# A change to a kernel

A Trainium2 kernel in Tile. Each change is traced through the code before it is run; then its result is given, and at the end why.

## The inputs

From the reference program:

~~~python
kernel_name = 'mk_seq_preln_d1_jaxref_r4_b75da5'
~~~

The reference program's inputs, by name, type and shape:

~~~text
L0_attn_x: float32 [4, 2048, 256]
L0_attn_Wq: float32 [256, 256]
L0_attn_bq: float32 [256]
L0_attn_Wk: float32 [256, 256]
L0_attn_bk: float32 [256]
L0_attn_Wv: float32 [256, 256]
L0_attn_bv: float32 [256]
L0_attn_Wo: float32 [256, 256]
L0_attn_bo: float32 [256]
L0_attn_prior_lambda: float32 []
L0_ffn_wqkv: float32 [2, 256, 1536]
L0_ffn_q_scale: float32 [2, 64]
L0_ffn_k_scale: float32 [2, 64]
L0_ffn_wo: float32 [2, 512, 256]
L0_ffn_ln_g: float32 [2, 256]
L0_ffn_ln_b: float32 [2, 256]
L0_ffn_w1: float32 [2, 256, 1364]
L0_ffn_b1: float32 [2, 1364]
L0_ffn_w2: float32 [2, 682, 256]
L0_ffn_b2: float32 [2, 256]
~~~

## The kernel

This version passes the check below. Parts that the changes do not touch are left out, as marked.

~~~python
from contextlib import ExitStack
from functools import partial
import numpy as np
import concourse.bass as bass
import concourse.tile as tile
from concourse import mybir
from concourse._compat import with_exitstack
F32 = mybir.dt.float32
F32R = mybir.dt.float32r
BF16 = mybir.dt.bfloat16
AF = mybir.ActivationFunctionType
ALU = mybir.AluOpType
AX = mybir.AxisListType
PSUM = bass.MemoryType.PSUM
DRAM = bass.MemoryType.DRAM
P = 128
SHIFT = (0, 112), (112, P - 1)
D = 256
B, N = 4, 2048
NC = N // P
QT = 512
NQT = N // QT
# ... lines 23 to 34 stand in the diff
WIDE = QT
SECOND, TURN = 21, 8
PART, FULLS, MORE, P1 = 2, 4, 2, 3
Q_BUFS, V_BUFS = 6, NC + 2
LOWEST = -3.0e38
DEPTH, LH, LD = 2, 8, 64
INNER = LH * LD
HID = 682
FULL = HID // P
TAIL = HID - FULL * P
TB = 64
NB = 2 * FULL + 1
# ... lines 47 to 81 left out
C_MASK, C_ID = 0, 3 * P
# ... lines 83 to 87 left out
    for at in (0, 2 * P):
# ... lines 89 to 99 left out
def rotary_tables():
    half = np.arange(0, LD, 2, dtype=np.float32)
# ... lines 102 to 104 left out
    base = (half + np.float32(0.4 * LD)) / np.float32(1.4 * LD)
    power = (t - np.float32(N // 2)) / np.float32(P // 2)
# ... lines 107 to 109 left out
    return np.ascontiguousarray(out.reshape(NC, P, 4, LD // 2).transpose(1, 0, 2, 3))
class Timetable:
    def __init__(self):
        self.runs = {}
        self.slot = 0
    def put(self, slot, piece):
        self.runs.setdefault(slot, []).append(piece)
    def add(self, gen, start, stride=1):
        def piece():
            if next(gen, self) is not self:
                self.put(self.slot + stride, piece)
        self.put(start, piece)
    def run(self, until=None):
        while self.runs and (until is None or self.slot < until):
            for piece in self.runs.pop(self.slot, []):
                piece()
            self.slot += 1
@with_exitstack
def encoder_kernel(
    ctx: ExitStack,
# ... lines 130 to 149 left out
):
    nc = tc.nc
    batches = x.shape[0]
    cp = ctx.enter_context(tc.tile_pool(name="const", bufs=1))
    small = ctx.enter_context(tc.tile_pool(name="small", bufs=4))
    dp = ctx.enter_context(tc.tile_pool(name="dram", bufs=1, space=DRAM))
# ... lines 156 to 158 left out
    ident = cst[:, C_ID : C_ID + P]
    nhalf = cp.tile([P, 16], F32, tag="nhalf", name="nhalf")
    nc.gpsimd.memset(nhalf, -0.5)
    lw, b1s, b2s, tables = [], [], [], []
    for l in range(DEPTH):
        w = {key: [P, 2, 2 * INNER] for key in "qkv"}
        w["wo"] = [P, 2, 4 * D]
        w["w1"] = [P, 2, 2 * NB * P]
        w["w2"] = [P, 2, (FULL + 1) * D]
        lw.append({key: dp.tile(v, F32, tag=f"{key}{l}", name=f"{key}{l}") for key, v in w.items()})
# ... lines 169 to 190 stand in the diff
            return wp.tile([P, width], F32, tag="s", name=f"s_{name}")
        def store(s, dst, at, name):
            width = s.shape[1]
            h = wp.tile([P, width], F32R, tag="h", name=f"h_{name}", bufs=1)
            low = wp.tile([P, width], F32R, tag="l", name=f"l_{name}", bufs=1)
            tc.keep_in_program_order(nc.scalar.copy(h, s))
            tc.keep_in_program_order(
                nc.gpsimd.tensor_tensor(low, s, h.bitcast(F32), ALU.subtract)
            )
            yield
            load(dst[:, 0, at : at + width], h.bitcast(F32))
            load(dst[:, 1, at : at + width], low.bitcast(F32))
        for l in range(DEPTH):
            w = lw[l]
            b1 = b1s[l]
# ... lines 206 to 211 left out
            with nc.allow_non_contiguous_dma(reason="bias by partition"):
                load(lb[:, 0], l_g[l].rearrange("(k p) -> p k", p=P))
                load(lb[:, 1], l_b[l].rearrange("(k p) -> p k", p=P))
                for i in range(2):
                    src = l_b1[l, i * HID : (i + 1) * HID]
# ... lines 217 to 244 left out
            half = LD // 2
            for c in range(0, NC, 2):
# ... lines 247 to 251 left out
                for i in (0, 2):
                    for h in range(2):
                        cols = slice(h * half, (h + 1) * half)
# ... lines 255 to 266 left out
            for k in range(2):
                rows = l_w1[l, k * P : (k + 1) * P, :]
                for at, n in ((0, 3), (3, 2), (FULL, 3), (FULL + 3, 2), (2 * FULL, 1)):
                    name = f"w1{l}{k}{at}"
                    s = staged(n * P, name)
                    if n > 1:
                        i, first = divmod(at, FULL)
                        first = i * HID + first * P
                        load(s, rows[:, first : first + n * P])
                    else:
                        nc.gpsimd.memset(s, 0.0)
# ... lines 278 to 289 stand in the diff
                    yield from store(s, w["w1"], (k * NB + at) * P, name)
                    yield
            for i in range(0, FULL + 1, 2):
                name = f"w2{l}{i}"
                s = staged(2 * D, name)
                n = min(2, FULL - i)
                load(
                    s[:, : n * D].rearrange("p (k f) -> p k f", f=D),
                    l_w2[l, i * P : (i + n) * P].rearrange("(k p) f -> p k f", p=P),
                )
                if n == 1:
                    nc.gpsimd.memset(s[:, D:], 0.0)
# ... lines 302 to 327 left out
    def dense(ps, lefts, rights, last=True, first=True):
# ... lines 329 to 336 left out
    def rows(t):
# ... lines 338 to 340 left out
    def kept(key):
        return [
            dp.tile([NC, P, D], F32, tag=f"{key}{b}", name=f"{key}{b}") for b in range(batches)
        ]
    x1s, fs = kept("x1"), [kept(f"f{l}") for l in range(DEPTH)]
    def attention():
        with ExitStack() as es:
            lp = es.enter_context(tc.tile_pool(name="lw", bufs=2))
            qp = es.enter_context(tc.tile_pool(name="ap", bufs=2))
            vp = es.enter_context(tc.tile_pool(name="av", bufs=1))
            ep = es.enter_context(tc.tile_pool(name="ae", bufs=8))
            kp = es.enter_context(tc.tile_pool(name="ak", bufs=1))
            op = es.enter_context(tc.tile_pool(name="ao", bufs=2))
            hp = es.enter_context(tc.tile_pool(name="ah", bufs=1))
            xp = es.enter_context(tc.tile_pool(name="ax", bufs=2))
            p1 = es.enter_context(tc.tile_pool(name="p1", bufs=P1, space=PSUM))
            p2 = es.enter_context(tc.tile_pool(name="p2", bufs=7 - P1, space=PSUM))
            pacc = es.enter_context(tc.tile_pool(name="pa", bufs=1, space=PSUM))
            def psum(name):
                return p2.tile([P, 512], F32, tag="ps", name=name)
# ... lines 361 to 374 left out
            def load_w(i):
                s = op.tile([P, 2, D], F32, tag="o", name=f"ws{i}")
# ... lines 377 to 379 left out
                nc.vector.scalar_tensor_tensor(
                    w[:, 1, i], s, scale, w[:, 0, i].bitcast(F32), ALU.mult, ALU.subtract
                )
            load_w(0)
            load_w(1)
            load_first(2)
            load_first(3)
# ... lines 387 to 402 stand in the diff
                ]
                for b in range(batches)
            ]
            stacks_d = [
# ... lines 407 to 420 stand in the diff
                    for _ in range(4):
                        yield
                mv = small.tile([P, 4, 2], F32, tag="mv4", name=f"mv_a{b}_{g}")
                for i in range(4):
                    st = small.tile([P, 1, 6], F32, tag="st1", name=f"st_a{b}_{g}_{i}")
                    nc.vector.bn_stats(st[:, 0, :], xt[:, i])
                    nc.vector.bn_aggr(mv[:, i, :], st)
                    yield
                var = small.tile([P, 4], F32, tag="var4", name=f"var_a{b}_{g}")
                rstd = small.tile([P, 4], F32, tag="rstd4", name=f"rstd_a{b}_{g}")
                nc.vector.tensor_scalar(var, mv[:, :, 1], EPS, None, ALU.add)
                nc.gpsimd.tensor_tensor(rstd, var, nhalf[:, :4], ALU.pow)
                neg = small.tile([P, 4], F32, tag="nmean", name=f"nmean_{b}_{g}")
                nc.vector.tensor_scalar(neg, mv[:, :, 0], -1.0, None, ALU.mult)
                eng = nc.gpsimd if b else nc.vector
                for i in range(4):
                    eng.tensor_scalar(
                        xt[:, i], xt[:, i], neg[:, i : i + 1], rstd[:, i : i + 1], ALU.add, ALU.mult
                    )
                yield
                if b:
                    yield
                    yield
                t = xts[b, g] = [
                    xp.tile([P, 2, QT], F32R, tag=f"xT{i}", name=f"xT{i}_{b}_{g}", bufs=XT_BUFS)
# ... lines 446 to 457 stand in the diff
            def store(queue, stack, cols, part, parts):
                for at, a in enumerate(parts):
                    queue.dma_start(
                        stack[:, at * HD : (at + 1) * HD, cols],
                        part[a],
                    )
            def f32r_parts(part, full, name):
                nc.gpsimd.tensor_copy(part[:, 0], full)
# ... lines 466 to 471 stand in the diff
                dense(
                    ps,
# ... lines 474 to 507 stand in the diff
                name = f"{b}_{m}_{i}"
                left, right = keys.pop((m, 2 * i)), keys.pop((m, 2 * i + 1))
                part = qp.tile([P, 2, QT], F32R, tag="part", name=f"partd_{name}", bufs=PART)
                nc.gpsimd.tensor_tensor(right, right, left, ALU.subtract)
                f32r_parts(part, right, name)
                yield
                store(
                    nc.gpsimd, stacks_d[b][m], slice(i * QT, (i + 1) * QT),
                    [part[:, a].bitcast(F32) for a in range(2)], K2,
                )
                yield
            def by_head(t):
                return t[:, : NH * VS].rearrange("p (h d) -> p h d", d=VS)
# ... lines 521 to 526 stand in the diff
                    dense(
                        ps[:, i * D : (i + 1) * D],
                        [[xT[a][:, k, tok] for a in range(2)] for k in range(2)],
                        [[w[:, a, 2, k, :] for a in range(2)] for k in range(2)],
                    )
                ts = []
                for i in range(2):
                    if b:
                        t = vp.tile([P, VW], F32, tag="vst", name=f"vst_{b}_{c + i}", bufs=2)
                    else:
                        t = vs[b, c + i] = vp.tile([P, VW], F32, tag="v", name=f"v_{b}_{c + i}", bufs=V_BUFS)
# ... lines 538 to 544 stand in the diff
                        ps[:, i * D : (i + 1) * D].rearrange("p (h d) -> p h d", d=HD),
                        bv_sb.rearrange("p (h d) -> p h d", d=HD),
                        ALU.add,
                    )
                    if b:
# ... lines 550 to 554 left out
            def projections(b, parts):
                for g in range(4):
                    if "first" in parts:
                        yield from normed(b, g)
                        for i in range(2):
                            yield from project_qk(b, i, 0, g)
                    if "second" in parts:
                        for i in range(2):
                            yield from project_qk(b, i, 1, g)
                    if "v" in parts:
                        for pair in range(2):
                            yield from project_v(b, g, pair)
                    if g % 2:
# ... lines 568 to 609 stand in the diff
                return lo - first, hi - first, lo - off, hi - off
            tops, negs = {}, {}
            def by_band(qc, kt):
                at = WIDE + kt * QT - qc * P
                first = WIDE - (REACH - 1)
                return wide[:, at : at + QT] if first - QT < at < first + BAND else None
            mores, pairs = {}, {}
            def chunk(u):
                return (u + TURN) % NC
            def apart(u, half):
                return any(by_band(chunk(u), 2 * half + i) is not None for i in range(2))
            def pair_of_products(u, right):
                h = u // NC
                if h not in tops:
# ... lines 624 to 637 stand in the diff
                qc, kt = chunk(u), 2 * half + right
                top = tops[u // NC][:, qc, kt : kt + 1]
                prior = by_band(qc, kt)
                if prior is None:
                    nc.vector.tensor_reduce(top, ps, AX.X, ALU.max)
                else:
                    nc.vector.tensor_tensor_reduce(
                        ps, ps, prior, 1.0, LOWEST, ALU.add, ALU.max, top
                    )
            def positive(u, half):
                more = mores[u, half] = ep.tile([P, QT], F32, tag="more", name=f"more_{u}_{half}", bufs=MORE)
                nc.scalar.activation(more, pairs.pop((u, 1, half)), AF.Relu)
            def both_max(u, half):
                ps, more = pairs.pop((u, 0, half)), mores.pop((u, half))
                nc.vector.tensor_tensor_reduce(
                    more, ps, more, 1.0, LOWEST, ALU.add, ALU.max,
# ... lines 654 to 690 stand in the diff
            def weigh(s):
                h, kc = divmod(s, NC)
                b, own = divmod(h, NH)
                if kc == 0:
                    accs[h] = pacc.tile([P, QT], F32, tag="acc", name=f"acc_{h}")
                acc = accs[h]
                for j in range(NQT):
                    nc.tensor.matmul(
# ... lines 699 to 704 stand in the diff
            o_all = {}
            def normalize(h):
                b, own = divmod(h, NH)
                if own == 0:
                    o_all[b] = hp.tile([P, NC, D], F32, tag="oall", name=f"oall{b}")
                o = outs.pop(h)
                ps = psum(f"ot_{h}")
                for i in range(4):
                    nc.tensor.transpose(
                        ps[:, i * P : (i + 1) * P], o[:, i * P : (i + 1) * P], ident
# ... lines 715 to 719 left out
                cols = slice(own * HD, (own + 1) * HD)
                o4 = o_all[b][:, :, cols].rearrange("p (j i) d -> p j i d", j=4)
                for j in range(4):
                    nc.vector.tensor_tensor(
                        o4[:, j], ps4[:, j, :, :HD], inv4[:, j].to_broadcast([P, 4, HD]), ALU.mult
                    )
            def residual(b):
                last = b == batches - 1
                queue = nc.sync if last else nc.gpsimd
                x1s_ = {}
                def fetch(g):
                    t = x1s_[g] = load_x(b, g, queue)
                    tc.keep_in_program_order(
                        nc.gpsimd.tensor_tensor(
# ... lines 734 to 764 stand in the diff
                        fetch(1)
                    elif not last and g:
                        fetch(g)
# ... lines 768 to 773 stand in the diff
                            dense(
                                ps[:, n * D : (n + 1) * D],
# ... lines 776 to 782 stand in the diff
                        )
                    queue.dma_start(group(x1s[b], g), x1)
                    mv = small.tile([P, 4, 2], F32, tag="mv4", name=f"mv_f{b}_{g}")
                    for i in range(4):
                        yield
                        st = small.tile([P, 1, 6], F32, tag="st1", name=f"st_f{b}_{g}_{i}")
                        nc.vector.bn_stats(st[:, 0, :], x1[:, i])
                        nc.vector.bn_aggr(mv[:, i, :], st)
                    var = small.tile([P, 4], F32, tag="var4", name=f"var_f{b}_{g}")
                    rstd = small.tile([P, 4], F32, tag="rstd4", name=f"rstd_f{b}_{g}")
                    nc.vector.tensor_scalar(var, mv[:, :, 1], EPS, None, ALU.add)
                    nc.gpsimd.tensor_tensor(rstd, var, nhalf[:, :4], ALU.pow)
                    neg = small.tile([P, 4], F32, tag="nmean", name=f"nmeanf_{b}_{g}")
# ... lines 796 to 813 left out
            for g in range(5):
# ... lines 815 to 819 left out
                for i in range(2 if g else 0):
                    for _ in project_qk(0, i, 0, g - 1):
                        pass
                if g in (2, 4):
                    for _ in differences(0, 0, g // 2 - 1):
# ... lines 825 to 831 stand in the diff
            bo_sb = hp.tile([P, D], F32, tag="bo", name="bo_sb")
            nc.sync.dma_start(bo_sb, bo.partition_broadcast(P))
            band = hp.tile([P, BAND], F32, tag="band", name="band")
            nc.sync.dma_start(band, consts[:, C_BAND:])
            nc.vector.tensor_scalar(band, band, lam_sb, None, ALU.mult)
            wide = hp.tile([P, 2 * QT + P], BF16, tag="wide", name="wide")
            first = WIDE - (REACH - 1)
            later(nc.gpsimd.memset(wide[:, :first], 0.0))
            later(nc.gpsimd.memset(wide[:, first + BAND :], 0.0))
            nc.vector.tensor_copy(wide[:, first : first + BAND], band)
            units = NH * NC
# ... lines 843 to 909 stand in the diff
            def pool(name, bufs, **kwargs):
                return es.enter_context(
                    tc.tile_pool(name=name, bufs=bufs, reuse_waits="tile", **kwargs)
                )
            w1p, tp, fp, wp, w2p = (
# ... lines 915 to 917 left out
            def psum(name):
                banks = pq if name.startswith("qkv_") else pp
                return banks.tile([P, 512], F32, tag="ps", name=name)
# ... lines 921 to 924 left out
            def load(l, keys):
                for key in keys:
                    src = lw[l][key]
# ... lines 928 to 935 left out
            def put(at, key, pieces):
                assert len(pieces) == len(AT[key]), key
                for slot, piece in zip(AT[key], pieces):
                    tt.put(at + slot, piece)
            def each(f, n):
                return [partial(f, i) for i in range(n)]
            def fetch(l, b, g):
# ... lines 943 to 947 left out
                first = 4 * g * P - 1
# ... lines 949 to 962 left out
            def project(at, l, b, c):
# ... lines 964 to 966 left out
                def start():
# ... lines 968 to 973 left out
                    for k in range(2):
                        src = shs[l, b, g][:, i, :] if k else fgs[l, b, g][:, i, :P]
# ... lines 976 to 992 left out
                def scale(i):
# ... lines 994 to 1000 left out
                    src = m["ps", i].rearrange("p (h d) -> p h d", h=LH)
# ... lines 1002 to 1094 left out
                def weights(pair):
                    for h in (2 * pair, 2 * pair + 1):
                        w = s["p"][:, h, :width]
                        nc.scalar.activation(
                            w, w, AF.Exp, bias=m["top"][:, h : h + 1],
                            scale=s["rn"][:, h : h + 1], accum_out=m["sums"][:, h : h + 1],
                        )
# ... lines 1102 to 1136 left out
                def weigh(half):
                    if half == 0:
                        m["po"] = psum(f"po_{name}").rearrange("p (a t) -> p a t", a=4)
                    for pair in (2 * half, 2 * half + 1):
                        for k in ks:
                            v = state[l, b, c if k == c % 2 else c - 1]["v"]
                            for par in range(2):
                                h = 2 * pair + par
                                nc.tensor.matmul(
                                    m["po"][par * LD : (par + 1) * LD, pair, :],
                                    v[:, h * LD : (h + 1) * LD],
                                    m["pT", pair][:, par, k, :],
                                    start=k == 0,
                                    stop=k == ks[-1],
                                )
# ... lines 1152 to 1168 left out
                def add():
                    own = fgs[l, b, c // 4][:, c % 4, :]
                    nc.vector.tensor_tensor(own, own, m["lo"], ALU.add)
                    state.pop((l, b, c - 1), None)
# ... lines 1173 to 1363 left out
def kernel(**inputs):
# ... lines 1365 to 1368 left out
    args = [
        nc.dram_tensor(f"in_{k}", v.shape, mybir.dt.from_np(v.dtype), kind="ExternalInput").ap()
        for k, v in arrays.items()
    ]
    args.append(nc.dram_tensor("out_0", (B, N, D), F32, kind="ExternalOutput").ap())
# ... lines 1374 to 1377 left out
~~~

## The check

Each version is built for the chip and then run in the instruction-level simulator with its race detector on. The run must end, and the outputs must be finite and agree with the reference within bounds. A version can fail by a data race, a semaphore race, a deadlock, NaN or inf, wrong values, a read of memory that it has not written, or a refusal by the build. The simulator fills memory that was never written with NaN and refuses most reads of bytes that still belong to an earlier tile. Tile gives a tile its slot at its first write; tiles of one tag take their slots in the order in which the code first writes them, while other ready work may be reordered; a deadlock over slots is found when the kernel is built.

## Change 1, to the kernel above

~~~diff
--- before.py
+++ after.py
@@ -23,12 +23,13 @@
 NH, HD = 16, 16
 VS = HD + 1
 VW = NH * VS + 16
-K1, KS, KM = 3 * HD, 6 * HD, 6 * HD + 3
+K1 = 3 * HD
 HALF = P // 2
 Q1, K2 = (0, 0, 1), (0, 1, 0)
 LEAD = 20
 PLACE_AT = 1
 LOAD_AT, WEIGHTS_AT, AHEAD = 2, 6, 5
+ORDER = "m' R A F r dR bA x0 B E L bB x2 W' dL x1 x3".split()
 PROJECT_AT, STRIDE, XT_BUFS = 60, 1, 4
 REACH = 60
 BAND = P + 2 * (REACH - 1)
@@ -169,22 +170,7 @@
         b1s.append(cp.tile([P, NB], F32, tag=f"b1{l}", name=f"b1{l}"))
         b2s.append(cp.tile([P, D], F32, tag=f"b2{l}", name=f"b2{l}"))
         tables.append(dp.tile([P, NC, 4, LD], F32, tag=f"td{l}", name=f"td{l}"))
-    def bf16_parts(eng, dst, src, rest):
-        eng.tensor_copy(dst[0], src)
-        eng.tensor_tensor(rest, src, dst[0], ALU.subtract)
-        eng.tensor_copy(dst[1], rest)
-        eng.tensor_tensor(dst[2], rest, dst[1], ALU.subtract)
-    lw, b1s, b2s, tables = [], [], [], []
-    for l in range(DEPTH):
-        w = {key: [P, 2, 2 * INNER] for key in "qkv"}
-        w["wo"] = [P, 2, 4 * D]
-        w["w1"] = [P, 2, 2 * NB * P]
-        w["w2"] = [P, 2, (FULL + 1) * D]
-        lw.append({key: dp.tile(v, F32, tag=f"{key}{l}", name=f"{key}{l}") for key, v in w.items()})
-        b1s.append(cp.tile([P, NB], F32, tag=f"b1{l}", name=f"b1{l}"))
-        b2s.append(cp.tile([P, D], F32, tag=f"b2{l}", name=f"b2{l}"))
-        tables.append(dp.tile([P, NC, 4, LD], F32, tag=f"td{l}", name=f"td{l}"))
-    def prepare_layers(wp, psum):
+    def prepare_layers(wp, psum, on_pe, behind):
         def load(dst, src):
             tc.keep_in_program_order(nc.sync.dma_start(dst, src))
         def staged(width, name):
@@ -278,12 +264,14 @@
                         load(s[:, :TAIL], rows[:, HID + FULL * P :])
                         load(s[:, TB : TB + TAIL], rows[:, FULL * P : HID])
                     yield
+                    yield from on_pe()
                     ps = psum(f"b1_{name}")
                     for i in range(n):
                         nc.tensor.matmul(
                             ps[:, i : i + 1], s[:, i * P : (i + 1) * P], lb[:, 1, k : k + 1],
                             start=True, stop=True,
                         )
+                    yield from behind()
                     nc.vector.tensor_tensor(b1[:, at : at + n], b1[:, at : at + n], ps[:, :n], ALU.add)
                     nc.gpsimd.tensor_scalar(s, s, lb[:, 0, k : k + 1], None, ALU.mult)
                     yield
@@ -387,16 +375,20 @@
             lam_sb = hp.tile([P, 1], F32, tag="lam", name="lam_sb")
             nc.sync.dma_start(lam_sb, lam.partition_broadcast(P))
             nc.vector.tensor_scalar(bqk_sb[:, 0, :], bqk_sb[:, 0, :], 0.25, None, ALU.mult)
-            ident_b = hp.tile([P, P], BF16, tag="idb", name="ident_b")
-            nc.vector.tensor_copy(ident_b, ident)
             vs = {}
             scratch_v = {b: dp.tile([NC, P, VW], F32, tag=f"sv{b}", name=f"sv{b}") for b in range(1, batches)}
-            q2, k2 = [], []
-            for i in range(2):
-                q2.append(kp.tile([P, N], BF16, tag=f"qs{i}", name=f"qs{i}"))
-                k2.append(kp.tile([P, N], BF16, tag=f"ks{i}", name=f"ks{i}"))
-                nc.gpsimd.memset(k2[i][KS:, :], 1.0)
-            stacks1 = [
+            def operand(name, cols, tail=0.0):
+                t = kp.tile([P, cols], F32R, tag=name, name=name)
+                for half in range(2):
+                    at = half * HALF + HALF // 2
+                    nc.gpsimd.memset(t[at : at + HALF // 2].bitcast(F32), tail)
+                return t
+            q1 = [operand(f"q1{i}", QT) for i in range(Q_BUFS)]
+            k1 = [operand(f"k1{i}", N // 2) for i in range(2)]
+            kds = [operand(f"kd{i}", QT) for i in range(2)]
+            k2 = [operand(f"k2{i}", QT, 1.0) for i in range(Q_BUFS)]
+            q2 = [operand(f"q2{i}", N // 2) for i in range(2)]
+            stacks = [
                 [
                     [dp.tile([8, K1, N], F32, tag=f"sm{i}{m}{b}", name=f"sm{i}{m}_{b}") for m in range(2)]
                     for i in range(2)
@@ -407,14 +399,15 @@
                 [dp.tile([8, K1, N // 2], F32, tag=f"sd{m}{b}", name=f"sd{m}_{b}") for m in range(2)]
                 for b in range(batches)
             ]
-            stacks2 = [
-                [
-                    [dp.tile([8, KS, N], BF16, tag=f"sw{i}{m}{b}", name=f"sw{i}{m}_{b}") for m in range(2)]
-                    for i in range(2)
-                ]
-                for b in range(batches)
-            ]
             xts, keys = {}, {}
+            phase = {"at": None, "taken": False}
+            def on_pe():
+                while phase["at"] is not None and (phase["at"] or phase["taken"]):
+                    yield
+                phase["taken"] = True
+            def behind():
+                while phase["at"] == 0:
+                    yield
             def normed(b, g):
                 xt = load_x(b, g) if b else x_first[:, 4 * g : 4 * g + 4]
                 if b:
@@ -446,12 +439,13 @@
                     for i in range(2)
                 ]
                 for k in range(2):
+                    yield from on_pe()
                     ps = psum(f"xt_{b}_{g}_{k}")
                     for i in range(4):
                         nc.tensor.transpose(
                             ps[:, i * P : (i + 1) * P], xt[:, i, k * P : (k + 1) * P], ident
                         )
-                    yield
+                    yield from behind()
                     nc.scalar.copy(t[0][:, k], ps)
                     yield
                     nc.vector.tensor_tensor(t[1][:, k], ps, t[0][:, k].bitcast(F32), ALU.subtract)
@@ -466,6 +460,7 @@
                 nc.gpsimd.tensor_tensor(part[:, 1], full, part[:, 0].bitcast(F32), ALU.subtract)
             def project_qk(b, i, m, g):
                 name = f"{b}_{i}_{m}_{g}"
+                yield from on_pe()
                 ps = psum(f"pqk_{name}")
                 xT = xts[b, g]
                 feats = slice(m * P, (m + 1) * P)
@@ -474,34 +469,25 @@
                     [[w[:, a, i, k, feats] for a in range(2)] for k in range(2)],
                     [[xT[a][:, k] for a in range(2)] for k in range(2)],
                 )
-                yield
+                yield from behind()
                 bias = bqk_sb[:, i, m : m + 1]
-                full = qp.tile([P, QT], F32, tag="full", name=f"full_{name}", bufs=FULLS)
-                if i:
-                    keys[m, g] = full
+                first = not (b or m)
                 part = qp.tile([P, 2, QT], F32R, tag="part", name=f"part_{name}", bufs=PART)
-                cols = slice(g * QT, (g + 1) * QT)
-                first = not (b or m)
-                nc.scalar.activation(full, ps, AF.Identity, bias=bias)
+                if i or not first:
+                    full = qp.tile([P, QT], F32, tag="full", name=f"full_{name}", bufs=FULLS)
+                    nc.scalar.activation(full, ps, AF.Identity, bias=bias)
+                    if i:
+                        keys[m, g] = full
                 if first:
                     nc.scalar.activation(part[:, 0], ps, AF.Identity, bias=bias)
                     nc.vector.scalar_tensor_tensor(
                         part[:, 1], ps, bias, part[:, 0].bitcast(F32), ALU.add, ALU.subtract
                     )
-                yield
-                if not first:
+                else:
                     f32r_parts(part, full, name)
                 store(
-                    nc.sync, stacks1[b][i][m], cols,
+                    nc.sync, stacks[b][i][m], slice(g * QT, (g + 1) * QT),
                     [part[:, a].bitcast(F32) for a in range(2)], K2 if i else Q1,
-                )
-                yield
-                small_part = qp.tile([P, 3, QT], BF16, tag="bpart", name=f"bpart_{name}", bufs=1)
-                rest = qp.tile([P, QT], F32, tag="rest", name=f"rest_{name}", bufs=1)
-                bf16_parts(nc.gpsimd, [small_part[:, a] for a in range(3)], full, rest)
-                store(
-                    nc.sync, stacks2[b][i][m], cols, [small_part[:, a] for a in range(3)],
-                    (0, 1, 2, 0, 1, 0) if i else (0, 0, 0, 1, 1, 2),
                 )
                 yield
             def differences(b, m, i):
@@ -521,6 +507,7 @@
             def project_v(b, g, pair):
                 c = 4 * g + 2 * pair
                 xT = xts[b, g]
+                yield from on_pe()
                 ps = psum(f"pv_{b}_{c}")
                 for i in range(2):
                     tok = slice((2 * pair + i) * P, (2 * pair + i + 1) * P)
@@ -538,7 +525,7 @@
                     nc.gpsimd.memset(by_head(t)[:, :, HD:], 1.0)
                     nc.gpsimd.memset(t[:, NH * VS :], 0.0)
                     ts.append(t)
-                yield
+                yield from behind()
                 for i in range(2):
                     nc.vector.tensor_tensor(
                         by_head(ts[i])[:, :, :HD],
@@ -568,42 +555,29 @@
                         for m in range(2):
                             if ("first", "second")[m] in parts:
                                 yield from differences(b, m, g // 2)
-            q1, k1, kds = {}, {}, {}
             def own_stack(stacks, h):
                 b, own = divmod(h, NH)
                 return stacks[b], own // 8, own % 8
-            def load_queries(piece):
-                h, i = divmod(piece, NQT)
-                if h >= batches * NH:
-                    return
-                of, m, r = own_stack(stacks1, h)
-                t = q1[piece] = kp.tile([P, QT], F32R, tag="q1", name=f"q1_{piece}", bufs=Q_BUFS)
-                first = (i * QT + TURN * P) % N
-                for half in range(2):
+            def load_halves(dst, src, starts, n):
+                for half, at in enumerate(starts):
                     nc.sync.dma_start(
-                        t[half * HALF : half * HALF + K1, :].bitcast(F32),
-                        of[0][m][r, :, first : first + QT],
-                    )
+                        dst[half * HALF : half * HALF + K1, :].bitcast(F32), src[:, at : at + n]
+                    )
+            def load_piece(dst, piece, i, turn):
+                h, at = divmod(piece, NQT)
+                if h < batches * NH:
+                    of, m, r = own_stack(stacks, h)
+                    first = (at * QT + turn * P) % N
+                    load_halves(dst[piece % Q_BUFS], of[i][m][r], (first, first), QT)
             def load_keys(h):
-                of, m, r = own_stack(stacks1, h)
-                k1[h] = kp.tile([P, N // 2], F32R, tag="k1", name=f"k1_{h}", bufs=2)
-                kds[h] = kp.tile([P, QT], F32R, tag="kd", name=f"kd_{h}", bufs=2)
-                for half in range(2):
-                    rows = slice(half * HALF, half * HALF + K1)
-                    nc.sync.dma_start(
-                        k1[h][rows, :].bitcast(F32),
-                        of[1][m][r, :, half * (N // 2) : (half + 1) * (N // 2)],
-                    )
-                of = own_stack(stacks_d, h)[0]
-                for half in range(2):
-                    rows = slice(half * HALF, half * HALF + K1)
-                    nc.sync.dma_start(
-                        kds[h][rows, :].bitcast(F32), of[m][r, :, half * QT : (half + 1) * QT]
-                    )
+                of, m, r = own_stack(stacks, h)
+                load_halves(k1[h % 2], of[1][m][r], (0, N // 2), N // 2)
+                load_halves(kds[h % 2], own_stack(stacks_d, h)[0][m][r], (0, QT), QT)
             def load_weights(h):
-                of, m, r = own_stack(stacks2, h)
-                nc.sync.dma_start(k2[h % 2][:KS, :], of[1][m][r])
-                nc.sync.dma_start(q2[h % 2][:KS, :], of[0][m][r])
+                of, m, r = own_stack(stacks, h)
+                load_halves(q2[h % 2], of[0][m][r], (0, N // 2), N // 2)
+            def half_rows(half):
+                return slice(half * HALF, (half + 1) * HALF)
             def in_band(first, at):
                 off = at * P - (REACH - 1)
                 lo, hi = max(first, off), min(first + QT, off + BAND)
@@ -624,14 +598,15 @@
                     tops[h] = small.tile([P, NC, 4], F32, tag="tops", name=f"tops_{h}")
                     nc.gpsimd.memset(tops[h], LOWEST)
                 for half in range(2):
-                    rows = slice(half * HALF, half * HALF + K1)
+                    rows = half_rows(half)
                     if right and not apart(u, half):
-                        keys = kds[h][rows, :]
+                        keys = kds[h % 2][rows, :]
                     else:
-                        keys = k1[h][rows, right * QT : (right + 1) * QT]
+                        keys = k1[h % 2][rows, right * QT : (right + 1) * QT]
                     ps = pairs[u, right, half] = p1.tile([P, QT], F32, tag="s1", name=f"s1_{u}_{right}{half}")
                     nc.tensor.matmul(
-                        ps, q1[u // 4][rows, u % 4 * P : (u % 4 + 1) * P], keys, start=True, stop=True
+                        ps, q1[u // 4 % Q_BUFS][rows, u % 4 * P : (u % 4 + 1) * P], keys,
+                        start=True, stop=True,
                     )
             def tile_max(u, right, half):
                 ps = pairs.pop((u, right, half))
@@ -654,37 +629,55 @@
                     tops[u // NC][:, chunk(u), 2 * half : 2 * half + 1],
                 )
             def negate(h):
-                neg = small.tile([P, NC], F32, tag="neg", name=f"neg_{h}")
-                nc.vector.tensor_reduce(neg, tops.pop(h), AX.X, ALU.max, negate=True)
-                part = negs[h] = small.tile([P, 3, NC], BF16, tag="negp", name=f"negp_{h}")
-                rest = small.tile([P, NC], F32, tag="negr", name=f"negr_{h}")
-                bf16_parts(nc.vector, [part[:, i] for i in range(3)], neg, rest)
+                neg = small.tile([P, 2, NC // 2], F32, tag="neg", name=f"neg_{h}")
+                nc.vector.tensor_reduce(
+                    neg.rearrange("p a c -> p (a c)"), tops.pop(h), AX.X, ALU.max, negate=True
+                )
+                part = negs[h] = small.tile([P, 2, 2, NC // 2], F32R, tag="negp", name=f"negp_{h}")
+                nc.vector.tensor_copy(part[:, :, 0], neg)
+                nc.vector.tensor_tensor(part[:, :, 1], neg, part[:, :, 0].bitcast(F32), ALU.subtract)
             def place_max(h):
                 part = negs.pop(h)
-                pt = p2.tile([P, 2 * QT], BF16, tag="ps", name=f"mt_{h}")
-                nc.tensor.transpose(pt[: 3 * NC, :P], part.rearrange("p a c -> p (a c)"), ident_b)
-                row = small.tile([3 * NC, P], BF16, tag="row", name=f"row_{h}", bufs=1)
-                nc.scalar.copy(row, pt[: 3 * NC, :P])
-                nc.sync.dma_start(
-                    q2[h % 2][KS:KM, :], row
+                pt = psum(f"mt_{h}")
+                nc.tensor.transpose(
+                    pt[: 2 * NC, :P], part.rearrange("p h a c -> p (h a c)").bitcast(F32), ident
                 )
+                row = small.tile([2 * NC, P], F32R, tag="row", name=f"row_{h}", bufs=1)
+                nc.scalar.copy(row, pt[: 2 * NC, :P])
+                for half in range(2):
+                    at = half * HALF + K1
+                    nc.sync.dma_start(
+                        q2[h % 2][at : at + 2, :].bitcast(F32), row[half * NC : (half + 1) * NC].bitcast(F32)
+                    )
             es_, sums, accs, outs = {}, {}, {}, {}
+            def prior_of(s, j):
+                return in_band(j * QT, s % NC)
             def by_dve(s, j):
-                lo, hi = in_band(j * QT, s % NC)[:2]
+                lo, hi = prior_of(s, j)[:2]
                 return lo < hi
-            def score(s, j):
+            def tiles_of(s):
+                both = [[0, 2], [1, 3]]
+                if not any(by_dve(s, j) for j in both[0]):
+                    both.reverse()
+                return both
+            def in_turn(s):
+                return [j for pair in tiles_of(s) for j in sorted(pair, key=lambda j: by_dve(s, j))]
+            def score_pair(s, n):
                 h, kc = divmod(s, NC)
-                q, k = q2[h % 2], k2[h % 2]
-                ps = sums[s, j] = psum(f"s2_{s}_{j}")
-                lo, hi, blo, bhi = in_band(j * QT, kc)
-                nc.tensor.matmul(
-                    ps, k[:KM, kc * P : (kc + 1) * P], q[:KM, j * QT : (j + 1) * QT],
-                    start=True, stop=True,
-                )
-            def add_prior(s, j):
-                ps = sums[s, j]
-                lo, hi, blo, bhi = in_band(j * QT, s % NC)
-                nc.vector.tensor_tensor(ps[:, lo:hi], ps[:, lo:hi], band[:, blo:bhi], ALU.add)
+                for j in tiles_of(s)[n]:
+                    rows = half_rows(j // 2)
+                    ps = sums[s, j] = psum(f"s2_{s}_{j}")
+                    nc.tensor.matmul(
+                        ps, k2[s // 4 % Q_BUFS][rows, kc % 4 * P : (kc % 4 + 1) * P],
+                        q2[h % 2][rows, j % 2 * QT : (j % 2 + 1) * QT],
+                        start=True, stop=True,
+                    )
+            def add_priors(s, n):
+                for j in tiles_of(s)[n]:
+                    if by_dve(s, j):
+                        lo, hi, blo, bhi = prior_of(s, j)
+                        ps = sums[s, j]
+                        nc.vector.tensor_tensor(ps[:, lo:hi], ps[:, lo:hi], band[:, blo:bhi], ALU.add)
             def weights(s, j):
                 e = es_[s, j] = ep.tile([P, QT], F32, tag="e", name=f"e_{s}_{j}")
                 nc.scalar.activation(e, sums.pop((s, j)), AF.Exp)
@@ -699,6 +692,8 @@
                         acc[32 * j : 32 * j + 32, :], vs[b, kc][:, own * VS : own * VS + 32],
                         es_.pop((s, j)), start=kc == 0, stop=kc == NC - 1,
                     )
+            def keep(s):
+                h, kc = divmod(s, NC)
                 if kc == NC - 1:
                     o = outs[h] = op.tile([P, QT], F32, tag="o", name=f"o_{h}")
                     nc.scalar.copy(o, accs.pop(h))
@@ -734,31 +729,28 @@
                             t, t, bo_sb.unsqueeze(1).to_broadcast([P, 4, D]), ALU.add
                         )
                     )
-                oTs, pss = [], {}
-                for n in range(10):
-                    if n < 8:
-                        g, k = divmod(n, 2)
-                        if k == 0:
-                            oTs.append([
-                                xp.tile([P, 2, QT], F32R, tag=f"xT{i}", name=f"oT{i}_{b}_{g}", bufs=XT_BUFS)
-                                for i in range(2)
-                            ])
-                        ps = pss[n] = psum(f"oT_{b}_{g}_{k}")
-                        for i in range(4):
-                            nc.tensor.transpose(
-                                ps[:, i * P : (i + 1) * P],
-                                o_all[b][:, 4 * g + i, k * P : (k + 1) * P],
-                                ident,
-                            )
-                    if 1 <= n < 9:
-                        g, k = divmod(n - 1, 2)
-                        nc.scalar.copy(oTs[g][0][:, k], pss[n - 1])
-                    if 2 <= n:
-                        g, k = divmod(n - 2, 2)
-                        nc.vector.tensor_tensor(
-                            oTs[g][1][:, k], pss.pop(n - 2), oTs[g][0][:, k].bitcast(F32), ALU.subtract
+                oTs = []
+                for n in range(8):
+                    g, k = divmod(n, 2)
+                    if k == 0:
+                        oTs.append([
+                            xp.tile([P, 2, QT], F32R, tag=f"xT{i}", name=f"oT{i}_{b}_{g}", bufs=XT_BUFS)
+                            for i in range(2)
+                        ])
+                    yield from on_pe()
+                    ps = psum(f"oT_{b}_{g}_{k}")
+                    for i in range(4):
+                        nc.tensor.transpose(
+                            ps[:, i * P : (i + 1) * P],
+                            o_all[b][:, 4 * g + i, k * P : (k + 1) * P],
+                            ident,
                         )
+                    yield from behind()
+                    nc.scalar.copy(oTs[g][0][:, k], ps)
                     yield
+                    nc.vector.tensor_tensor(
+                        oTs[g][1][:, k], ps, oTs[g][0][:, k].bitcast(F32), ALU.subtract
+                    )
                 fetch(0)
                 for g in range(4):
                     if last and g == 0:
@@ -768,6 +760,7 @@
                     x1 = x1s_.pop(g)
                     oT = oTs[g]
                     for i in (0, 2):
+                        yield from on_pe()
                         ps = psum(f"ao_{b}_{g}_{i}")
                         for n in range(2):
                             tok = slice((i + n) * P, (i + n + 1) * P)
@@ -776,7 +769,7 @@
                                 [[oT[a][:, k, tok] for a in range(2)] for k in range(2)],
                                 [[w[:, a, 3, k, :] for a in range(2)] for k in range(2)],
                             )
-                        yield
+                        yield from behind()
                         nc.vector.tensor_tensor(
                             x1[:, i : i + 2], x1[:, i : i + 2],
                             ps.rearrange("p (c f) -> p c f", c=2), ALU.add,
@@ -825,7 +818,7 @@
                         pass
             load_keys(0)
             for i in range(AHEAD):
-                load_queries(i)
+                load_piece(q1, i, 0, TURN)
             load_weights(0)
             bv_sb = hp.tile([P, D], F32, tag="bv", name="bv_sb")
             nc.sync.dma_start(bv_sb, bv.partition_broadcast(P))
@@ -843,67 +836,69 @@
             total = batches * units
             fillers = Timetable()
             fillers.add(projections(0, ("v",)), 0)
-            fillers.add(projections(0, ("second",)), SECOND, 2)
-            fillers.add(prepare_layers(lp, psum), 24)
+            fillers.add(projections(0, ("second",)), 2 * SECOND, 2)
+            fillers.add(prepare_layers(lp, psum, on_pe, behind), 48, 2)
             for b in range(batches):
                 if b:
-                    fillers.add(projections(b, ("first", "second", "v")), (b - 1) * units + PROJECT_AT, STRIDE)
-                fillers.add(residual(b), (b + 1) * units + LEAD + 3)
+                    fillers.add(projections(b, ("first", "second", "v")), 2 * ((b - 1) * units + PROJECT_AT), STRIDE)
+                fillers.add(residual(b), 2 * ((b + 1) * units + LEAD + 3))
+            def fill(t, at):
+                phase["at"], phase["taken"] = at, False
+                fillers.run(2 * t + at + 1)
             es.enter_context(tc.manual_schedule(engines={mybir.EngineType.PE, mybir.EngineType.Activation, mybir.EngineType.DVE}))
             for t in range(total + LEAD + 3):
-                s = t - LEAD
                 h, at = divmod(t, NC)
                 if at == LOAD_AT and h + 1 < batches * NH:
                     load_keys(h + 1)
                 if at == WEIGHTS_AT and 0 < h < batches * NH:
                     load_weights(h)
                 if t % 4 == 1:
-                    load_queries(t // 4 + AHEAD)
-                tiles = list(range(NQT)) if 0 <= s < total else []
-                early = [j for j in tiles if by_dve(s, j)]
-                order = early + [j for j in tiles if j not in early]
-                halves = [i for i in range(2) if apart(t, i)] if t < total else []
-                others = [i for i in range(2) if i not in halves] if t < total else []
-                if 0 <= s - 1 < total:
-                    weights(s - 1, last_order[-1])
-                if t < total:
-                    pair_of_products(t, 1)
-                    for i in others:
-                        positive(t, i)
-                    for i in halves:
-                        tile_max(t, 1, i)
-                for i, j in enumerate(order[:3]):
-                    score(s, j)
-                    if j in early:
-                        add_prior(s, j)
-                    if i:
-                        weights(s, waiting if len(early) > 1 and i == 1 else j)
-                    if i == 0 or len(early) > 1 and i == 1:
-                        waiting = j
-                if t < total:
-                    pair_of_products(t, 0)
-                    for i in halves:
-                        tile_max(t, 0, i)
-                    for i in others:
-                        both_max(t, i)
-                for j in order[3:]:
-                    score(s, j)
-                    weights(s, waiting)
-                last_order = order
-                if 0 <= s - 1 < total:
-                    weigh(s - 1)
-                b, at = divmod(s - 1 - (NH - 1) * NC, NH * NC)
+                    load_piece(q1, t // 4 + AHEAD, 0, TURN)
+                if (t - LEAD) % 4 == 1 and t - LEAD > -4 * AHEAD:
+                    load_piece(k2, (t - LEAD) // 4 + AHEAD, 1, 0)
+                for step in ORDER:
+                    what, u = step.rstrip("'"), t - step.count("'")
+                    s = u - LEAD
+                    if what in "RLrm" or what in ("dR", "dL"):
+                        if not 0 <= u < total:
+                            continue
+                        if what in "RL":
+                            pair_of_products(u, int(what == "R"))
+                        for half in range(2):
+                            if apart(u, half):
+                                if what[0] == "d":
+                                    tile_max(u, int(what == "dR"), half)
+                            elif what == "r":
+                                positive(u, half)
+                            elif what == "m":
+                                both_max(u, half)
+                    elif what in "FE":
+                        fill(t, int(what == "E"))
+                    elif not 0 <= s < total:
+                        continue
+                    elif what in "AB":
+                        score_pair(s, int(what == "B"))
+                    elif what[0] == "b":
+                        add_priors(s, int(what == "bB"))
+                    elif what[0] == "x":
+                        weights(s, in_turn(s)[int(what[1])])
+                    else:
+                        weigh(s)
+                s = t - LEAD - 1
+                if 0 <= s < total:
+                    keep(s)
+                b, at = divmod(s - (NH - 1) * NC, NH * NC)
                 if 0 <= at < NC and 0 <= b < batches - 1:
                     load_v(b + 1, at)
-                fillers.run(t + 1)
                 h, at = divmod(t - NC, NC)
                 if 0 <= h < batches * NH and at == 0:
                     negate(h)
                 if 0 <= h < batches * NH and at == PLACE_AT:
                     place_max(h)
-                h, at = divmod(s - NC - 1, NC)
+                h, at = divmod(s - NC, NC)
                 if 0 <= h < batches * NH and at == 0:
                     normalize(h)
+            phase["at"] = None
             fillers.run()
     def local_layers():
         with ExitStack() as es:
~~~

### Trace

1. The diff, in order.
 - Constants: `KS`, `KM` go; `ORDER` is added.
 - The second, duplicate `lw, b1s, b2s, tables` block and `bf16_parts` go; `prepare_layers` gains `on_pe, behind`.
 - `b1` matmul: `on_pe()` before its PSUM tile, `behind()` before the VectorE add.
 - `ident_b` and the BF16 `q2`/`k2` go; persistent F32R tiles `q1`(6), `k1`(2), `kds`(2), `k2`(6), `q2`(2) come from `operand`.
 - `stacks1`/`stacks2` become `stacks`; a `phase` dict with `on_pe` and `behind` is added.
 - `normed`, `project_qk`, `project_v`, `residual`: bare yields become phase waits.
 - Loads become `load_halves`/`load_piece`; matmuls take 64 rows.
 - `negate`/`place_max` use two F32R parts; scores run in pairs of tag `ps`.
 - The fillers get doubled slots and strides; the loop walks `ORDER`, with `fill` called twice per trip.

2. Removed duplicates. The first `lw`, `b1s`, `b2s`, `tables` block remains and is what `prepare_layers` uses. The printed users of `bf16_parts`, `KS` and `KM` are all rewritten. Nothing is lost in the printed lines.

3. Operand bytes. Does every row of a 64-row half have a writer? `operand` memsets partitions 32..63 and 96..127; `load_halves` writes 0..47 and 64..111. All 128 are covered, with 48..63 keeping the tail. For `k2` the tail is 1.0; for `q2` it is 0.0, with rows 48 and 49 replaced by the maxima. The product adds hi + low of the negated maximum and zeros, which is right.
   Space per partition: the new tiles take 12+8+4+12+8 = 44 KiB against 12+8+4+8+8 = 40 KiB; `bpart` (3 KiB), `rest` (2 KiB) and `ident_b` (256 B) go. Use falls.

4. `place_max`. `part` is `[P, 2, 2, 8]`, flattened to 32 columns; the transpose fills `pt[:32, :P]`. Rows 0..7 are the hi part of chunks 0..7, rows 8..15 the low part. The DMA sends 16×128 = 2048 values to 2×1024, hi into row 48 and low into row 49. Order and count agree.

5. Piece slots. Does a `k2` load overwrite a piece still to be read? At t=1, `t - LEAD` = -19, -19 % 4 = 1 and -19 // 4 = -5, so piece 0 is loaded. Piece 6 is loaded at s=5 into slot 0, whose piece 0 was last read at s=3. For `q1`, t=5 loads piece 6 after u=3. Closed by these counts and by Tile's dependency tracking.

6. Score banks. `score_pair` puts j and j+2 into two `psum` tiles, rows 0..63 and 64..127. The Trainium skill's PSUM page forbids different row tiles writing one bank at once; two live tiles have separate banks. That closes it.

7. Phase and slots. `fill(t, at)` sets `phase["at"]` and calls `fillers.run(2 * t + at + 1)`. At t=0, F runs slot 0 with at=0 and E runs slot 1 with at=1. At t=21, F runs slot 42 and E runs slot 43. Every even slot is therefore run with at=0 and every odd slot with at=1. F and E are reached on every trip, as their branch has no range test.

8. Stride-1 fillers. `projections(0, ("v",))` takes PE at an even slot, waits in `behind` while at=0, and resumes at the next odd slot with at=1. It progresses.

9. Stride-2 fillers. Can `fillers.add(projections(0, ("second",)), 2 * SECOND, 2)` leave `behind`? It starts at slot 42, and `self.put(self.slot + stride, piece)` sends it to 44, 46, 48, all even. `on_pe` lets it through at a slot where `taken` is false. It then issues the matmuls of `project_qk(0, 0, 1, 0)` and enters `while phase["at"] == 0: yield`. Each later resumption is again at an even slot, where at is 0. It never leaves while the loop runs. Only `phase["at"] = None` after the loop frees it. `prepare_layers`, at 48 with stride 2, sticks at its first `behind` in the same way.

10. What the stuck filler holds. `project_qk(0, 1, 1, 0)` and all m=1 work of g=1..3 are issued only after the loop. They read `xts[0, g]`, so the four batch-0 `xT` pairs stay live until then. `XT_BUFS` is 4, and batch 0 has filled all four slots of tags `xT0` and `xT1`.
    Batch 1 starts at slot 2·60 = 120, t=60. Its `normed(1, 0)` makes another tile of those tags and first writes it with `nc.scalar.copy(t[0][:, k], ps)`. Its slot needs a batch-0 tile released, and release depends on all its readers. The reader `project_qk(0, 1, 1, 0)` is a PE matmul traced after the loop.

11. Could the late matmul be moved ahead? `tc.manual_schedule` names PE, Activation and DVE, and the fillers run inside it, so those engines keep the written order. ScalarE stops at the copy; PE stops at the scores that need the PSUM tiles ScalarE's exponentials free; the late matmul lies behind them. This is a closed cycle: copy waits for slot, slot waits for late matmul, late matmul waits behind PE work that waits for ScalarE.

12. Other consequences. The stuck `pqk` tile keeps one of the 7 − 3 = 4 `ps` banks. At t=109, `load_piece(q1, 32, ...)` reads `stacks[0][0][1]` for head 8, and `load_keys(8)` follows at t=114; none of that DRAM has been written by then. That is a read of unwritten memory, but it comes after the t=60 point in written order.

13. Weighing. The operand, maximum and bank changes hold up. The parity of stride 2 against `behind` is certain on every schedule. The first effect is the slot cycle on `xT` at batch 1, which the build should find as a deadlock; the read of unwritten stacks at head 8 is the second candidate. The forecast is a deadlock.

Verdict before the run: it deadlocks (chance of passing: 4 in 100).

### Result

The version deadlocked.

~~~text
DeadlockException: Deadlock detected!
Tile vst_1_2_3320 (needed by I-3321, InstMemset from kernel.py::525) is waiting for a slot of tag 'vst' of pool 'av' (bufs=2); all of that tag's slots are held by vst_1_0_3263, vst_1_1_3266.
Tile x1_2_4122 (needed by I-4123, InstDMACopy from kernel.py::351) is waiting for a slot of tag 'x' of pool 'ax' (bufs=2); all of that tag's slots are held by x1_0_2632, x1_1_3364.
Tile tops_8_5792 (needed by I-5793, InstMemset from kernel.py::599) is waiting for a slot of tag 'tops' of pool 'small' (bufs=4); all of that tag's slots are held by tops_4_2796, tops_5_3557, tops_6_4315, tops_7_5067.
Tile s2_47_0_2957 (needed by I-2958, InstMatmult from kernel.py::670) is waiting for a slot of tag 'ps' of pool 'p2' (bufs=4); all of that tag's slots are held by b1_w1000_2908, pqk_0_0_1_0_1059, s2_47_3_2944, xt_1_0_0_2946.
Tile xT0_1_0_2872 (needed by I-2961, InstTensorCopy from kernel.py::449) is waiting for a slot of tag 'xT0' of pool 'ax' (bufs=4); all of that tag's slots are held by xT0_0_0_253, xT0_0_1_292, xT0_0_2_359, xT0_0_3_441.
If the tiles on a line above must be live at the same time, raise bufs= for their tag or give some of them another tag.
  line 1369, in kernel: with tile.TileContext(nc) as tc:
~~~

## Trying a fix

Step 9 found it, with steps 10 and 11: stride 2 keeps both fillers on even slots. The held `ps` tiles `pqk_0_0_1_0_1059` and `b1_w1000_2908` are their stuck products; `xT0_1_0_2872` waits on the four batch-0 `xT0` tiles. The repair must alternate slot parity.

~~~diff
--- before.py
+++ after.py
@@ -837,6 +837,6 @@
             fillers = Timetable()
             fillers.add(projections(0, ("v",)), 0)
-            fillers.add(projections(0, ("second",)), 2 * SECOND, 2)
-            fillers.add(prepare_layers(lp, psum, on_pe, behind), 48, 2)
+            fillers.add(projections(0, ("second",)), 2 * SECOND, 1)
+            fillers.add(prepare_layers(lp, psum, on_pe, behind), 48, 1)
             for b in range(batches):
                 if b:
~~~

With stride 1, matmuls go at an even slot and `behind` opens at the next odd one. Eight `project_qk` pieces and two `differences` take about 20 slots from 42, before slot 120 and the head-8 loads. At `B` one score bank, two new ones and one filler bank make four. The risks are that filler work, closer together, meets in `ps`, and that faults the deadlock hid, including those in left-out lines, now show. Those risks are moderate. Chance of passing: 85 in 100.

The patched version passed the check.

The run confirms the parity cause and that the meetings in `ps` named as a risk did not stop this version; the patched version was not run on a chip. The patch cures the fault and keeps the phases. It gives up the spacing of two slots between the steps of both fillers. No run tested either changed line alone. The bare `yield` in `on_pe` and `behind` still follows the filler's stride, so another even stride would stick again.

## Why change 1 failed

The rule comes from the code: a generator that waits for a phase can leave only if some later resumption falls in that phase, and an even stride over two alternating phases never changes parity. Before the change these fillers had no phase waits, so any stride made progress. With PE, Activation and DVE in written order, readers written after the loop cannot come forward to release their slots. The `vst`, `x` and `tops` lines are likely work queued behind this stall.

On a chip. The build stops while the instructions are being ordered, so no program exists and nothing reaches a chip.

The trace in hindsight. The forecast was right, by the true cause: step 9 decided it, and steps 10 and 11 followed it to the `xT` slots. The message confirms step 12's "keeps one of the 7 − 3 = 4 `ps` banks" and shows a second stuck tile, `b1_w1000_2908`, from the filler that step 9 also named.

Step 1's "doubled slots and strides" is false for the strides: only that of `prepare_layers` went from 1 to 2. The "second" filler already had stride 2, and the others keep theirs. Step 9 reads both strides from the code, so the forecast does not rest on that phrase.

Step 11 gives the cycle in general terms; the message names its members, `xt_1_0_0_2946` and `s2_47_3_2944` filling the other two `ps` slots.

Step 12's second fault, head 8 reading unwritten stacks, was not reached. It follows from the same parity. In the patched version the filler leaves `behind` at the next slot, so its cause is gone.

To carry over. When a change makes a cooperatively scheduled filler wait on a phase that alternates by slot, check each filler's start and stride against the phase's period: an even stride never meets the other parity. Then list which tile slots the stuck filler and its unissued readers hold.
